# A change to a kernel

A Trainium2 kernel in raw Bass. Each change is traced through the code before it is run; then its result is given, and at the end why.

## The inputs

From the reference program:

~~~python
kernel_name = 'mk_gnn_resnorm_d2_gnn_r8_3d6af7'
~~~

The reference program's inputs, by name, type and shape:

~~~text
x: float32 [12500, 128]
src: int32 [400000]
dst: int32 [400000]
edge_attr_64: float32 [400000, 64]
L0_gnn_eps: float32 [1]
L0_gnn_W1: float32 [128, 128]
L0_gnn_b1: float32 [128]
L0_gnn_W2: float32 [128, 128]
L0_gnn_b2: float32 [128]
L1_gnn_W1: float32 [320, 128]
L1_gnn_b1: float32 [128]
L1_gnn_ln_g: float32 [128]
L1_gnn_ln_b: float32 [128]
L1_gnn_W2: float32 [128, 128]
L1_gnn_b2: float32 [128]
L1_gnn_gate_w: float32 [64, 1]
L1_gnn_gate_b: float32 [1]
L1_gnn_W_ih: float32 [384, 128]
L1_gnn_b_ih: float32 [384]
L1_gnn_W_hh: float32 [384, 128]
L1_gnn_b_hh: float32 [384]
~~~

## The kernel

This version passes the check below. Parts that the changes do not touch are left out, as marked.

~~~python
import concourse.bass as bass
from concourse import mybir
from contextlib import ExitStack
F32 = mybir.dt.float32
I32 = mybir.dt.int32
ALU = mybir.AluOpType
ACT = mybir.ActivationFunctionType
AX = mybir.AxisListType
P = 128
J = 5
G = P * J
W = 32
U = 4
WIDE = 256
LN_EPS = 1e-5
def kernel_body(nc, x, src, dst, edge_attr_64, L0_gnn_eps, L0_gnn_W1, L0_gnn_b1, L0_gnn_W2, L0_gnn_b2,
                    L1_gnn_W1, L1_gnn_b1, L1_gnn_ln_g, L1_gnn_ln_b, L1_gnn_W2, L1_gnn_b2, L1_gnn_gate_w,
                    L1_gnn_gate_b, L1_gnn_W_ih, L1_gnn_b_ih, L1_gnn_W_hh, L1_gnn_b_hh, out):
# ... lines 19 to 36 stand in the diff
    src_v = src.rearrange("(t p j) -> t p j", p=P, j=J)
    dst_v = dst.rearrange("(t p j) -> t p j", p=P, j=J)
    ef_v = edge_attr_64.rearrange("(t p j) d -> t p j d", p=P, j=J)
    with ExitStack() as ctx:
        def sb(name, shape, dt=F32):
            return ctx.enter_context(nc.sbuf_tensor(name, shape, dt))
        def ps(name, shape):
# ... lines 44 to 58 stand in the diff
        drel = sb("drel", [P, U, J])
        rings = sb("rings", [P, U * J * D + U * J * C])
        Gx = rings[:, 0:U * J * D].rearrange("p (u j d) -> p u j d", u=U, j=J)
        Ce = rings[:, U * J * D:].rearrange("p (u j c) -> p u j c", u=U, j=J)
        CTx = sb("CTx", [P, 2 * J * P])
        CT = CTx[0:C, :].rearrange("c (s e) -> c s e", s=2)
# ... lines 65 to 77 left out
        Sg = sb("Sg", [P, 2, J, W])
        msg = sb("msg", [P, 2, J, M])
# ... lines 80 to 87 stand in the diff
        b1c = sb("b1c", [P, 1])
# ... lines 89 to 96 left out
        lnb_c = sb("lnb_c", [P, 1])
# ... lines 98 to 139 stand in the diff
                s[name] = sem(name)
            return s[name]
        class Step:
            def __init__(self, static, i=None):
                self.static, self.i = static, i
            def back(self, lag):
                return Step(self.static - lag, self.i)
# ... lines 147 to 153 left out
            def lap(self):
                return self.static // U if self.i is None else self.i + self.static // U
            def since(self, first):
                return self.i is not None or self.static >= first
            def within(self, count):
                return self.i is not None or 0 <= self.static < count
        def turns(eng, count, lag, body, top=None, peel=2 * U):
# ... lines 161 to 171 left out
        def settled(eng):
            eng.sem_inc(S("settled"), 1)
# ... lines 174 to 176 left out
        def bases(eng, regs, t):
            eng.load(regs, base_i[0:1, bass.ds(t.t + OFF, U)])
# ... lines 179 to 186 stand in the diff
            @property
            def rows(self):
                return N - (NT - 1) * R if self.last else R
        def due(t, lag):
            b = t.back(lag)
            if b.slot or (b.i is None and not 0 <= b.lap < NT):
                return None
            return Tile(b.lap, b.i is None and b.lap == 0, b.i is None and b.lap == NT - 1)
        def tiles(eng, body):
            body(Tile(0, True, False))
# ... lines 197 to 210 stand in the diff
            return v.rearrange("(a d) -> a d", a=1)
# ... lines 212 to 231 left out
        def _(sp):
# ... lines 233 to 240 left out
            def load_group(layer, t):
                if t.since(U):
                    sp.wait_ge(S(f"gathered{layer}_{t.slot}"), t.lap * (16 * J))
                sp.dma_start(idx[:, t.slot, :], src_v[t.t, :, :]).then_inc(S(f"idx{layer}_{t.slot}"), 16)
                if t.since(U):
                    sp.wait_ge(S(f"onehot{layer}"), t.t - (U - 1))
                sp.dma_start(dsti[:, t.slot, :], dst_v[t.t, :, :]).then_inc(S(f"dst{layer}_{t.slot}"), 16)
# ... lines 248 to 271 left out
            with sp.Else():
# ... lines 273 to 276 left out
                def body(q):
                    load_x(q, xa, "xa_loaded", "x_turned")
                    load_x(q, xr, "xr_loaded", "z_made")
                    store_x1(q)
                    store_pq(q)
# ... lines 282 to 329 stand in the diff
            pool.iota(share_i[:, :], pattern=[[R // U, T]], base=0, channel_multiplier=0).then_inc(S("iota_made"), 1)
            pool.memset(ones[:, :], 1.0).then_inc(S("ones_made"), 1)
            pool.wait_ge(S("ones_made"), 1)
            pool.affine_select(out=ident[:, :], in_=ones[:, :], compare_op=ALU.is_equal, fill=0.0, base=0,
                               pattern=[[1, P]], channel_multiplier=-1).then_inc(S("ident_made"), 1)
            general = flag(pool)
            def gather(to, table, index, name):
                settled(pool)
                for j in range(J):
                    pool.indirect_dma_start(to[:, j, :], None, table,
                                            bass.IndirectOffsetOnAxis(ap=index[:, j:j + 1], axis=0)).then_inc(S(name), 16)
# ... lines 341 to 344 left out
                    def body(t, _):
                        pool.wait_ge(S(f"idx{layer}_{t.slot}"), (t.lap + 1) * 16)
                        if t.since(U):
                            pool.wait_ge(S("h_added" if layer else "sums_made0"), t.t - (U - 1))
                        gather(Gx[:, t.slot], table, idx[:, t.slot], f"gathered{layer}_{t.slot}")
# ... lines 350 to 357 left out
        def _(pe):
# ... lines 359 to 362 left out
            for a in range(0, T, 512):
                n = min(512, T - a)
                mm = pe.matmul(cp[:, a:a + n], ones[0:1, :], base_f[0:1, a:a + n], start=True, stop=True)
            mm.then_inc(S("base_spread"), 1)
            pe.wait_ge(S("consts"), 16 * len(consts))
            for a in range(2):
                for k in range(3):
                    mm = pe.transpose(hp[a][:, k * P:(k + 1) * P], Wg[:, a, k, :], ident[:, :])
# ... lines 371 to 373 left out
            def window_sums(layer, t):
# ... lines 375 to 379 left out
                for j in range(J):
                    if layer:
                        mm = pe.matmul(up[0:W, 0:M], Sg[:, t.slot % 2, j, :], msg[:, t.slot % 2, j, :],
# ... lines 383 to 444 left out
            with pe.Else():
                with pe.Fori(0, T) as t:
                    with pe.Fori(0, NW) as w:
                        pe.wait_ge(S("g_gathered0"), (t + 1) * (16 * J))
                        pe.wait_ge(S("g_wide0"), t * NW + w + 1)
                        for j in range(J):
                            mm = pe.matmul(cp[:, 0:WIDE], Gx[:, 0, j, :], wide[:, j, :], start=(j == 0), stop=(j == J - 1))
                        mm.then_inc(S("g_sums0"), 1)
                pe.wait_ge(S("g_summed0"), T + 1)
                def body(q):
                    turn_x(q)
                    hidden(q)
                    mlp(q)
                    turn_x1(q)
# ... lines 459 to 472 stand in the diff
                    if c.within(T):
                        pe.wait_ge(S("tile_copied"), c.t + 1)
                        pe.wait_ge(S(f"win_{c.slot}"), (c.lap + 1) * 16)
                        if c.since(2):
                            pe.wait_ge(S("h_added"), c.t - 1)
                            pe.wait_ge(S("ge_made"), c.t - 1)
                        for j in range(J):
# ... lines 480 to 502 stand in the diff
                            pe.matmul(cp[:, 0:WIDE], msg[:, 0, j, 0:D], wide[:, j, :], start=(j == 0), stop=(j == J - 1))
# ... lines 504 to 536 stand in the diff
            def copy_sums(layer, t):
                act.wait_ge(S(f"sums_made{layer}"), t.t + 1)
                if t.since(1):
                    act.wait_ge(S(f"sums_turned{layer}"), t.t)
                n = M if layer else D
                act.activation(Us[:, 0:n], up[0:W, 0:n], ACT.Copy).then_inc(S(f"sums_copied{layer}"), 1)
# ... lines 543 to 566 left out
            with act.Else():
                def body(q):
                    relu(q)
# ... lines 570 to 578 stand in the diff
                                       hp[k][:, HS[lo]:HS[lo] + (hi - lo) * (D + 1)].rearrange("p (j f) -> p j f", f=D + 1)[:, :, D:D + 1],
                                       ACT.Exp, scale=-1.0, bias=gbias[:, 1:2])
                a.then_inc(S(name), 1)
            def guess(k, sums, logs, name, n):
                for j in range(J):
                    a = act.activation(sq[:, j, :], h[:, k, j, :], ACT.Square, accum_out=ss[:, k, j:j + 1])
                a.then_inc(S(sums), 1)
                act.wait_ge(S(sums), n)
# ... lines 587 to 592 stand in the diff
                    b, c = t.back(1), t.back(3)
                    if c.within(T):
                        act.wait_ge(S("h_made"), c.t + 1)
                        if c.since(2):
                            act.wait_ge(S("msg_made"), c.t - 1)
# ... lines 598 to 653 stand in the diff
            v.tensor_reduce(fl[0:FR, 1:2], relv, AX.XY, ALU.min).then_inc(S("rel"), 1)
            v.wait_ge(S("rel"), 2)
            v.tensor_scalar(fl[0:FR, 3:4], fl[0:FR, 0:1], float(-(W - 1)), None, ALU.add).then_inc(S("rel"), 1)
            v.wait_ge(S("rel"), 3)
            v.scalar_tensor_tensor(fl[0:FR, 2:3], fl[0:FR, 1:2], -1.0, fl[0:FR, 3:4], ALU.mult, ALU.max).then_inc(S("range_rows"), 1)
            v.wait_ge(S("base_loaded"), 16)
            v.tensor_copy(base_f[:, :], base_i[0:1, OFF:OFF + T]).then_inc(S("base_float"), 1)
            v.wait_ge(S("range_row"), 1)
            v.wait_ge(S("iota_made"), 2)
            v.tensor_copy(share[:, :], share_i[:, :]).then_inc(S("rel"), 1)
# ... lines 664 to 683 left out
            def step(ins):
                steps[0] += 1
                ins.then_inc(S("tables"), 1)
            def after():
                v.wait_ge(S("tables"), steps[0])
# ... lines 689 to 729 left out
                    v.wait_ge(S("tile_turned" if layer else "sums_made0"), t.t - (U - 1))
# ... lines 731 to 810 left out
            regs = [v.alloc_register(f"dve_base{k}") for k in range(U)]
# ... lines 812 to 829 left out
            with v.Else():
# ... lines 831 to 836 left out
                def body(q):
                    y(q)
                    z(q)
                    x1_rows(q)
                    pq_rows(q)
# ... lines 842 to 873 stand in the diff
                v.tensor_scalar(g1[:, k, :], ge[:, k, :], 1.0, None, ALU.add).then_inc(S(name), 1)
            def newton_b(k, name):
                v.tensor_tensor(rc[:, k, :], ra[:, k, :], rb[:, k, :], ALU.mult)
                v.reciprocal(gate[:, k, :], g1[:, k, :]).then_inc(S(name), 1)
            def newton_c(k, name):
                v.scalar_tensor_tensor(r1[:, k, :], rc[:, k, :], 1.5, r0[:, k, :], ALU.add, ALU.mult).then_inc(S(name), 1)
# ... lines 880 to 886 stand in the diff
                lo, hi = ((0, 3), (3, J))[part]
# ... lines 888 to 895 stand in the diff
                    if d.within(T):
                        k = d.slot % 2
                        v.wait_ge(S("r0_made"), d.t + 1)
                        newton_a(k, "newton_a")
                    if c.within(T):
                        v.wait_ge(S("h_made"), c.t + 1)
                        v.wait_ge(S("ge_made"), c.t + 1)
                        v.wait_ge(S(f"gathered1_{c.slot}"), (c.lap + 1) * (16 * J))
                        if c.since(2):
                            v.wait_ge(S("scaled"), c.t - 1)
                        add_rows(hp[c.slot % 2], c.slot % 2, Gx[:, c.slot], 0)
                    if d.within(T):
                        v.wait_ge(S("newton_a"), d.t + 1)
# ... lines 909 to 914 stand in the diff
                        if d.since(2):
# ... lines 916 to 1001 stand in the diff
def kernel(**inputs):
# ... lines 1003 to 1016 left out
~~~

## The check

Each version is built for the chip and then run in the instruction-level simulator with its race detector on. The run must end, and the outputs must be finite and agree with the reference within bounds. A version can fail by a data race, a semaphore race, a deadlock, NaN or inf, wrong values, a read of memory that it has not written, or a refusal by the build. The simulator fills memory that was never written with NaN and refuses most reads of bytes that still belong to an earlier tile.

## Change 1, to the kernel above

~~~diff
--- before.py
+++ after.py
@@ -19,18 +19,16 @@
     N, D = x.shape
     E, ED = edge_attr_64.shape
     T = E // G
-    NB = -(-N // P)
-    NC = NB // 2
     R = N * U // T
     NT = -(-N // R)
-    NW = -(-NB * P // WIDE)
-    NPAD = NW * WIDE
+    NW = -(-N // WIDE)
+    NPAD = max(NW * WIDE, NT * R)
     C = ED + W
     M = D + 1
     FR, FG = 125, T // 125
     OFF = 1
     SLACK = 5
-    assert D == P and T * G == E and FR * FG == T and NB % 2 == 0 and R * T == N * U and R <= P
+    assert D == P and T * G == E and FR * FG == T and R * T == N * U and R <= P and N - 1 + W <= NT * R
     X1D = nc.dram_tensor("x1_rows", [NT * R, D], F32, kind="Internal").ap()
     PD = nc.dram_tensor("P_rows", [NT * R, D], F32, kind="Internal").ap()
     QD = nc.dram_tensor("Q_rows", [NT * R, D], F32, kind="Internal").ap()
@@ -44,15 +42,12 @@
             return ctx.enter_context(nc.psum_tensor(name, shape, F32))
         def sem(name):
             return ctx.enter_context(nc.semaphore(name))
-        aggT = sb("aggT", [P, max(NPAD, NT * R)])
+        aggT = sb("aggT", [P, NPAD])
         gsum = sb("gsum", [1, NPAD])
-        nodes = sb("nodes", [P, max(NB, 98), D])
+        scratch = sb("scratch", [P, 12256])
         base_bc = sb("base_bc", [P, T])
         base_i = sb("base_i", [1, T + OFF], I32)
-        mean = sb("mean", [P, NB])
-        rstd = sb("rstd", [P, NB])
-        rtmp = sb("rtmp", [P, NB])
-        rvar = sb("rvar", [P, NB])
+        rtmp = sb("rtmp", [1, 4])
         idx = sb("idx", [P, U, J], I32)
         idx2 = sb("idx2", [P, J], I32)
         dsti = sb("dsti", [P, U, J], I32)
@@ -80,8 +75,7 @@
         Us = sb("Us", [W, M])
         ident = sb("ident", [P, P])
         ones = sb("ones", [P, P])
-        nodes_flat = nodes[:, :, :].rearrange("p b d -> p (b d)")
-        iota_i = nodes_flat[:, 12000:12000 + WIDE].bitcast(I32)
+        iota_i = scratch[:, 12000:12000 + WIDE].bitcast(I32)
         iota = sb("iota", [P, WIDE])
         W1 = sb("W1", [P, D])
         W2 = sb("W2", [P, D])
@@ -98,42 +92,41 @@
         V2 = sb("V2", [P, D])
         b2row = sb("b2row", [1, 2, D])
         gbias = sb("gbias", [P, 2])
-        Wg = nodes_flat[:, 8000:8000 + 6 * D].rearrange("p (a c d) -> p a c d", a=2, c=3)
+        Wg = scratch[:, 8000:8000 + 6 * D].rearrange("p (a c d) -> p a c d", a=2, c=3)
         WgT = sb("WgT", [P, 2, 3 * D])
-        bi = nodes_flat[:, 9000:9000 + 3 * D]
-        bh = nodes_flat[:, 10000:10000 + 3 * D]
-        b1bc = nodes_flat[:, 6000:6000 + D]
-        b_bc = nodes_flat[:, 6200:6200 + D]
-        Wab = nodes_flat[:, 6400:6400 + 2 * D].rearrange("p (a d) -> p a d", a=2)
-        base_f = nodes_flat[0:1, 7000:7000 + T]
-        share_i = nodes_flat[0:1, 11000:11000 + T].bitcast(I32)
-        share = nodes_flat[0:1, 3300:3300 + T]
+        bi = scratch[:, 9000:9000 + 3 * D]
+        bh = scratch[:, 10000:10000 + 3 * D]
+        b1bc = scratch[:, 6000:6000 + D]
+        b_bc = scratch[:, 6200:6200 + D]
+        Wab = scratch[:, 6400:6400 + 2 * D].rearrange("p (a d) -> p a d", a=2)
+        base_f = scratch[0:1, 7000:7000 + T]
+        share_i = scratch[0:1, 11000:11000 + T].bitcast(I32)
+        share = scratch[0:1, 3300:3300 + T]
         gb = sb("gb", [P, 4 * D])
         fl = sb("fl", [P, 4])
         fl_i = sb("fl_i", [1, 2], I32)
         epsc = sb("epsc", [P, 1])
         zeros = sb("zeros", [P, R])
-        xb = Gx[:, :, 0:2, :]
-        xm = CTx[:, 0:8 * P].rearrange("p (s a n) -> p s a n", s=2, a=2)
-        gin = rings[:, 0:2048].rearrange("p (s a f) -> p s a f", s=2, a=2)
-        rz = rings[:, 2048:3072].rearrange("p (s a f) -> p s a f", s=2, a=2)
         wide = rings[:, 2 * J * D:2 * J * D + J * WIDE].rearrange("p (j w) -> p j w", j=J)
         assert J * WIDE <= 2 * J * D
-        bn = rings[:, 3100:3100 + NB * 6].rearrange("p (b k) -> p b k", k=6)
-        assert 3100 + NB * 6 <= 3712
-        x1s = rings[:, 3712:3712 + 4 * D].rearrange("p (s a d) -> p s a d", s=2, a=2)
         h_flat = h[:, :, :, :].rearrange("p s j d -> p (s j d)")
         xa, xr, zt, x1t = (h_flat[0:R, k * D:(k + 1) * D] for k in range(4))
         yT, hT, x1T = (h_flat[:, 4 * D + k * R:4 * D + (k + 1) * R] for k in range(3))
         PQ = h_flat[0:R, 6 * D:8 * D]
         st = h_flat[0:R, 8 * D:8 * D + 16]
         assert 3 * R <= 2 * D
-        nn = h_flat[:, 0:4 * D].rearrange("p (s a d) -> p s a d", s=2, a=2)
-        dd = h_flat[:, 4 * D:8 * D].rearrange("p (s a d) -> p s a d", s=2, a=2)
+        xa1, xr1, nn, t1, zd, z2t, ot = (scratch[0:R, k * D:(k + 1) * D] for k in range(7))
+        rz = scratch[0:R, 7 * D:9 * D]
+        xm = scratch[:, 9 * D:9 * D + 2 * R]
+        sq1 = scratch[0:R, 11 * D:11 * D + 16]
         hp = [ps(f"hp{i}", [P, 1024]) for i in range(2)]
         cp = ps("cp", [P, 1024])
         up = ps("up", [P, 512])
         vp = ps("vp", [P, 512])
+        xm_ps = up[:, 3 * P:3 * P + 2 * R] if 3 * P + 2 * R <= 512 else up[:, 512 - 2 * R:512]
+        assert 512 - 2 * R >= M and (J - 4) * P + 2 * D <= 512 and 2 * W + 2 * D <= 512
+        rz_ps = cp[0:R, J * P:J * P + 2 * D]
+        n_ps = vp[0:R, 2 * W:2 * W + 2 * D]
         s = {}
         def S(name):
             if name not in s:
@@ -179,8 +172,6 @@
             return [eng.snap(r, min_val=0, max_val=N - 1) for r in regs]
         def one_base(eng, t):
             return eng.value_load(base_i[0:1, t.t + OFF:t.t + OFF + 1], min_val=0, max_val=N - 1)
-        def blocks(t):
-            return bass.ds(t.t * 2, 2)
         class Tile:
             def __init__(self, n, first, last):
                 self.n, self.first, self.last = n, first, last
@@ -197,14 +188,12 @@
             with eng.Fori(1, NT - 1) as n:
                 body(Tile(n, False, False))
             body(Tile(NT - 1, False, True))
-        def cols(t):
-            return bass.ds(t.t * (2 * P), 2 * P)
         def hslots(k):
             return [512 * (j // 3) + (D + 1) * (j % 3) for j in range(J)]
         Y0 = (U - 1) + 4 + SLACK
-        LAG0, LAG1 = Y0 + 7, 8
-        PEEL0 = -(-LAG0 // U) * U
-        NPEEL = 4
+        Y1 = Y0 + 4
+        LAG0, LAG1 = Y0 + 6, Y1 + 9
+        PEEL0, PEEL1 = -(-LAG0 // U) * U, -(-LAG1 // U) * U
         HS = hslots(0)
         consts = []
         def row(v):
@@ -282,48 +271,46 @@
                 tiles(sp, body)
             sp.wait_ge(S("x1_stored"), 16 * NT)
             sp.wait_ge(S("pq_stored"), 32 * NT)
-            XB = 7
-            assert NB % XB == 0 and XB <= 2 * U
-            def load_x1(k):
-                n = NB // XB
-                sp.dma_start(nodes[:, k * n:(k + 1) * n, :],
-                             X1D[k * n * P:(k + 1) * n * P, :].rearrange("(b p) d -> p b d", p=P)).then_inc(S("x1_back"), 16)
+            def load_x1(q, to, name, used):
+                if not q.first:
+                    sp.wait_ge(S(used), q.n)
+                sp.dma_start(to, X1D[bass.ds(q.n * R, R), :]).then_inc(S(name), 16)
+            def store_out(q):
+                sp.wait_ge(S("out_made"), q.n + 1)
+                sp.dma_start(out[bass.ds(q.n * R, q.rows), :], ot[0:q.rows, :]).then_inc(S("out_stored"), 16)
             with sp.If(general == 0):
                 def body(t, base):
-                    if not t.within(T):
-                        return
-                    load_group(1, t)
-                    if t.since(U):
-                        sp.wait_ge(S("tile_turned"), t.t - (U - 1))
-                    sp.dma_start(Ce[:, t.slot, :, 0:ED], ef_v[t.t, :, :, :]).then_inc(S(f"ef_{t.slot}"), 16)
-                    if t.since(U):
-                        sp.wait_ge(S("h_made"), t.t - (U - 1))
-                    if base is None:
-                        base = one_base(sp, t)
-                    sp.dma_start(rhs[ED:C, t.slot, 0:D], QD[bass.ds(base, W), :]).then_inc(S(f"win_{t.slot}"), 16)
-                    if t.i is None and t.static < XB:
-                        load_x1(t.static)
+                    if t.within(T):
+                        load_group(1, t)
+                        if t.since(U):
+                            sp.wait_ge(S("tile_turned"), t.t - (U - 1))
+                        sp.dma_start(Ce[:, t.slot, :, 0:ED], ef_v[t.t, :, :, :]).then_inc(S(f"ef_{t.slot}"), 16)
+                        if t.since(U):
+                            sp.wait_ge(S("h_made"), t.t - (U - 1))
+                        if base is None:
+                            base = one_base(sp, t)
+                        sp.dma_start(rhs[ED:C, t.slot, 0:D], QD[bass.ds(base, W), :]).then_inc(S(f"win_{t.slot}"), 16)
+                    if due(t, Y1 - 2):
+                        load_x1(due(t, Y1 - 2), xa1, "xa1_loaded", "xm_mm")
+                    if due(t, Y1 + 4):
+                        load_x1(due(t, Y1 + 4), xr1, "xr1_loaded", "z2_made")
+                    if due(t, Y1 + 9):
+                        store_out(due(t, Y1 + 9))
                 regs = [sp.alloc_register(f"sp_base{k}") for k in range(U)]
-                turns(sp, T, 0, body, top=lambda t: bases(sp, regs, t))
+                turns(sp, T, LAG1, body, top=lambda t: bases(sp, regs, t), peel=PEEL1)
             with sp.Else():
-                for k in range(XB):
-                    load_x1(k)
                 with sp.Fori(0, T) as t:
                     sp.wait_ge(S("g_summed1"), t + 1)
                     sp.dma_start(idx[:, 0, :], src_v[t, :, :]).then_inc(S("g_idx1"), 16)
                     sp.dma_start(dsti[:, 0, :], dst_v[t, :, :]).then_inc(S("g_idx1"), 16)
                     sp.dma_start(idx2[:, :], dst_v[t, :, :]).then_inc(S("g_idx1"), 16)
                     sp.dma_start(Ce[:, 3, :, 0:ED], ef_v[t, :, :, :]).then_inc(S("g_idx1"), 16)
-            def body(t, _):
-                sp.wait_ge(S("out_made"), t.t + 1)
-                last = t.i is None and t.static == NC - 1
-                for a in range(2):
-                    n = min(P, N - (NC - 1) * 2 * P - a * P) if last else P
-                    sp.dma_start(out[bass.ds(t.t * (2 * P) + a * P, n), :],
-                                 xb[0:n, t.slot, a, :]).then_inc(S(f"stored_{t.slot}"), 16)
-            turns(sp, NC, 0, body, peel=NPEEL)
-            for k in range(U):
-                sp.wait_ge(S(f"stored_{k}"), 32 * len(range(k, NC, U)))
+                def body(q):
+                    load_x1(q, xa1, "xa1_loaded", "xm_mm")
+                    load_x1(q, xr1, "xr1_loaded", "z2_made")
+                    store_out(q)
+                tiles(sp, body)
+            sp.wait_ge(S("out_stored"), 16 * NT)
         @block.gpsimd
         def _(pool):
             pool.iota(iota_i[:, :], pattern=[[1, WIDE]], base=0, channel_multiplier=0).then_inc(S("iota_made"), 1)
@@ -459,14 +446,47 @@
                     pq(q)
                 tiles(pe, body)
             pe.wait_ge(S("pq_made"), NT)
+            def mix(q):
+                pe.wait_ge(S("xa1_loaded"), (q.n + 1) * 16)
+                if not q.first:
+                    pe.wait_ge(S("xm_copied"), q.n)
+                settled(pe)
+                pe.transpose(xm_ps[:, 0:R], xa1, ident[0:R, 0:R])
+                at = bass.ds(q.n * R, R)
+                pe.matmul(xm_ps[:, R:2 * R], V2[:, :], aggT[:, at], start=True, stop=False)
+                pe.matmul(xm_ps[:, R:2 * R], b2row[0:1, 1, :], gsum[0:1, at], start=False, stop=True).then_inc(S("xm_mm"), 1)
+            def gru_rz(q):
+                pe.wait_ge(S("xm_copied"), q.n + 1)
+                if not q.first:
+                    pe.wait_ge(S("rz_clamped"), q.n)
+                settled(pe)
+                pe.matmul(rz_ps, ones[0:1, 0:R], gb[0:1, 0:2 * D], start=True, stop=False)
+                pe.matmul(rz_ps, xm[:, R:2 * R], WgT[:, 0, 0:2 * D], start=False, stop=False)
+                pe.matmul(rz_ps, xm[:, 0:R], WgT[:, 1, 0:2 * D], start=False, stop=True).then_inc(S("rz_mm"), 1)
+            def gru_n(q):
+                pe.wait_ge(S("xm_copied"), q.n + 1)
+                if not q.first:
+                    pe.wait_ge(S("n_in"), q.n)
+                settled(pe)
+                for k, a in ((0, R), (1, 0)):
+                    to = n_ps[:, k * D:(k + 1) * D]
+                    pe.matmul(to, ones[0:1, 0:R], gb[0:1, (2 + k) * D:(3 + k) * D], start=True, stop=False)
+                    mm = pe.matmul(to, xm[:, a:a + R], WgT[:, k, 2 * D:3 * D], start=False, stop=True)
+                mm.then_inc(S("n_mm"), 1)
             with pe.If(general == 0):
                 def body(t, _):
                     b, c = t.back(1), t.back(2)
+                    if due(t, Y1 + 2):
+                        if b.within(T + 1):
+                            pe.wait_ge(S("tile_copied"), b.t)
+                        gru_rz(due(t, Y1 + 2))
                     if b.within(T):
                         pe.wait_ge(S("onehot1"), b.t + 1)
                         pe.wait_ge(S(f"ef_{b.slot}"), (b.lap + 1) * 16)
                         if b.since(1):
                             pe.wait_ge(S("tile_copied"), b.t)
+                        if due(t, Y1 + 3):
+                            pe.wait_ge(S("rz_clamped"), due(t, Y1 + 3).n + 1)
                         for j in range(J):
                             mm = pe.transpose(cp[0:C, j * P:(j + 1) * P], Ce[:, b.slot, j, :], ident[:, :])
                         mm.then_inc(S("tile_turned"), 1)
@@ -480,23 +500,36 @@
                             mm = pe.matmul(hp[c.slot % 2][:, HS[j]:HS[j] + D + 1], CT[:, c.slot % 2, j * P:(j + 1) * P],
                                            rhs[:, c.slot, :], start=True, stop=True)
                         mm.then_inc(S("h_made"), 1)
+                    if due(t, Y1 + 4):
+                        pe.wait_ge(S("n_in"), due(t, Y1 + 4).n + 1)
                     if t.back(6).within(T):
                         turn_sums(1, t.back(6))
+                    if due(t, Y1 + 3):
+                        if t.back(7).within(T):
+                            pe.wait_ge(S("added1"), t.back(7).t + 1)
+                        gru_n(due(t, Y1 + 3))
+                    if due(t, Y1 + 1):
+                        pe.wait_ge(S("xm_copied"), due(t, Y1 + 1).n + 1)
+                    if due(t, Y1):
+                        pe.wait_ge(S("added1"), t.t - 7 if t.i is not None else min(t.static - 7, T))
+                        if t.back(6).within(T):
+                            pe.wait_ge(S("sums_copied1"), t.back(6).t + 1)
+                        mix(due(t, Y1))
                     if t.back(5).within(T):
                         window_sums(1, t.back(5))
-                turns(pe, T, LAG1, body)
+                turns(pe, T, LAG1, body, peel=PEEL1)
             with pe.Else():
                 with pe.Fori(0, T) as t:
                     pe.wait_ge(S("g_idx1"), (t + 1) * 64)
                     settled(pe)
                     for j in range(J):
                         mm = pe.transpose(cp[0:ED, j * P:(j + 1) * P], Ce[:, 3, j, 0:ED], ident[:, :])
-                    mm.then_inc(S("g_turned"), 1)
-                    pe.wait_ge(S("g_copied"), t + 1)
+                    mm.then_inc(S("tile_turned"), 1)
+                    pe.wait_ge(S("tile_copied"), t + 1)
                     for j in range(J):
                         mm = pe.matmul(hp[0][:, HS[j]:HS[j] + D + 1], CT[0:ED, 0, j * P:(j + 1) * P],
                                        rhs[0:ED, 0, :], start=True, stop=True)
-                    mm.then_inc(S("g_h_made"), 1)
+                    mm.then_inc(S("h_made"), 1)
                     with pe.Fori(0, NW) as w:
                         pe.wait_ge(S("g_wide1"), t * NW + w + 1)
                         for j in range(J):
@@ -504,33 +537,12 @@
                         for j in range(J):
                             mm = pe.matmul(cp[0:1, 512:512 + WIDE], msg[:, 0, j, D:M], wide[:, j, :], start=(j == 0), stop=(j == J - 1))
                         mm.then_inc(S("g_sums1"), 1)
-            pe.wait_ge(S("layer1_summed"), 1)
-            def body(t, _):
-                if t.within(NC):
-                    if t.since(2):
-                        pe.wait_ge(S("xm_copied"), t.t - 1)
-                    pe.wait_ge(S("x1_placed"), t.t + 1)
-                    o = 512 * (t.slot % 2)
-                    for a in range(2):
-                        pe.transpose(cp[:, o + a * P:o + (a + 1) * P], x1s[:, t.slot % 2, a, :], ident[:, :])
-                    pe.matmul(cp[:, o + 2 * P:o + 4 * P], V2[:, :], aggT[:, cols(t)], start=True, stop=False)
-                    pe.matmul(cp[:, o + 2 * P:o + 4 * P], b2row[0:1, 1, :], gsum[0:1, cols(t)],
-                              start=False, stop=True).then_inc(S("xm_mm"), 1)
-                b = t.back(1)
-                if b.within(NC):
-                    pe.wait_ge(S("xm_copied"), b.t + 1)
-                    if b.since(2):
-                        pe.wait_ge(S("gin_made"), b.t - 1)
-                    for a in range(2):
-                        to = hp[b.slot % 2][:, 512 * a:512 * (a + 1)]
-                        x1T = xm[:, b.slot % 2, 0, a * P:(a + 1) * P]
-                        mT = xm[:, b.slot % 2, 1, a * P:(a + 1) * P]
-                        pe.matmul(to[:, 0:2 * D], mT, WgT[:, 0, 0:2 * D], start=True, stop=False)
-                        pe.matmul(to[:, 0:2 * D], x1T, WgT[:, 1, 0:2 * D], start=False, stop=True)
-                        pe.matmul(to[:, 2 * D:3 * D], mT, WgT[:, 0, 2 * D:3 * D], start=True, stop=True)
-                        mm = pe.matmul(to[:, 3 * D:4 * D], x1T, WgT[:, 1, 2 * D:3 * D], start=True, stop=True)
-                    mm.then_inc(S("gru_mm"), 1)
-            turns(pe, NC, 2, body, peel=NPEEL)
+                pe.wait_ge(S("g_summed1"), T + 1)
+                def body(q):
+                    mix(q)
+                    gru_rz(q)
+                    gru_n(q)
+                tiles(pe, body)
         @block.scalar
         def _(act):
             general = flag(act)
@@ -570,9 +582,6 @@
                     root(q)
                     copy_x1T(q)
                 tiles(act, body)
-            def std(n):
-                act.wait_ge(S("var_made"), n)
-                act.activation(rtmp[:, :], rvar[:, :], ACT.Sqrt).then_inc(S("std_made"), 1)
             def gate_exp(k, name):
                 for lo, hi in ((0, 3), (3, J)):
                     a = act.activation(ge[:, k, lo:hi].unsqueeze(2),
@@ -587,6 +596,26 @@
                 act.activation(lnv[:, k, :], ss[:, k, :], ACT.Ln, scale=1.0 / D, bias=epsc[:, 0:1]).then_inc(S(logs), 1)
                 act.wait_ge(S(logs), n)
                 act.activation(r0[:, k, :], lnv[:, k, :], ACT.Exp, scale=-0.5).then_inc(S(name), 1)
+            def copy_xm(q):
+                act.wait_ge(S("xm_mm"), q.n + 1)
+                if not q.first:
+                    act.wait_ge(S("rz_mm"), q.n)
+                    act.wait_ge(S("n_mm"), q.n)
+                act.activation(xm, xm_ps, ACT.Copy).then_inc(S("xm_copied"), 1)
+            def rz_exp(q):
+                act.wait_ge(S("rz_clamped"), q.n + 1)
+                act.activation(rz, rz, ACT.Exp, scale=-1.0).then_inc(S("rz_exp"), 1)
+                yield
+            def n_exp(q):
+                act.wait_ge(S("n_clamped"), q.n + 1)
+                act.activation(nn, nn, ACT.Exp, scale=2.0).then_inc(S("n_exp"), 1)
+                yield
+            def guess_out(q):
+                act.wait_ge(S("var_z2"), q.n + 1)
+                act.activation(sq1[:, 9:10], sq1[:, 8:9], ACT.Ln).then_inc(S("z2_log"), 1)
+                yield
+                act.wait_ge(S("z2_log"), q.n + 1)
+                act.activation(sq1[:, 10:11], sq1[:, 9:10], ACT.Exp, scale=-0.5).then_inc(S("z2_guess"), 1)
             act.preload_act_table_set("natural_log_exp_and_others")
             with act.If(general == 0):
                 def body(t, _):
@@ -598,56 +627,50 @@
                         gate_exp(c.slot % 2, "ge_made")
                     if t.back(6).within(T):
                         copy_sums(1, t.back(6))
+                    if due(t, Y1 + 1):
+                        if t.back(6).within(T):
+                            act.wait_ge(S("sums_made1"), t.back(6).t + 1)
+                        copy_xm(due(t, Y1 + 1))
                     if b.within(T):
                         act.wait_ge(S("tile_turned"), b.t + 1)
                         if b.since(2):
                             act.wait_ge(S("h_made"), b.t - 1)
                         act.activation(CT[:, b.slot % 2, :], cp[0:C, 0:J * P], ACT.Copy).then_inc(S("tile_copied"), 1)
+                    part = iter(())
+                    if due(t, Y1 + 3):
+                        part = rz_exp(due(t, Y1 + 3))
+                    if due(t, Y1 + 5):
+                        part = n_exp(due(t, Y1 + 5))
+                    if due(t, Y1 + 7):
+                        part = guess_out(due(t, Y1 + 7))
+                    next(part, None)
                     if c.within(T):
                         act.wait_ge(S("h_added"), c.t + 1)
                         if c.since(1):
                             act.wait_ge(S("squares"), c.t)
                         guess(c.slot % 2, "squares", "logs", "r0_made", c.t + 1)
-                turns(act, T, LAG1, body)
+                    for _ in part:
+                        pass
+                turns(act, T, LAG1, body, peel=PEEL1)
             with act.Else():
                 with act.Fori(0, T) as t:
-                    act.wait_ge(S("g_turned"), t + 1)
-                    act.activation(CT[0:ED, 0, :], cp[0:ED, 0:J * P], ACT.Copy).then_inc(S("g_copied"), 1)
-                    act.wait_ge(S("g_h_made"), t + 1)
-                    gate_exp(0, "g_ge_made")
-                    act.wait_ge(S("g_h_added"), t + 1)
-                    guess(0, "g_squares", "g_logs", "g_r0_made", t + 1)
-            act.wait_ge(S("layer1_summed"), 1)
-            act.wait_ge(S("x1_back"), 16 * (7))
-            def body(t, _):
-                if t.within(NC):
-                    k = t.slot % 2
-                    if t.since(2):
-                        act.wait_ge(S("xm_mm"), t.t - 1)
-                    act.activation(x1s[:, k], nodes[:, blocks(t), :], ACT.Copy).then_inc(S("x1_placed"), 1)
-                    act.wait_ge(S("xm_mm"), t.t + 1)
-                    if t.since(2):
-                        act.wait_ge(S("gru_mm"), t.t - 1)
-                    act.activation(xm[:, k], cp[:, 512 * k:512 * (k + 1)].rearrange("p (a n) -> p a n", a=2), ACT.Copy).then_inc(S("xm_copied"), 1)
-                b = t.back(2)
-                if b.within(NC):
-                    k = b.slot % 2
-                    act.wait_ge(S("gin_made"), b.t + 1)
-                    if b.since(2):
-                        act.wait_ge(S("z2_made"), b.t - 1)
-                    act.activation(rz[:, k], gin[:, k, :, 0:2 * D], ACT.Sigmoid).then_inc(S("rz_made"), 1)
-                c = t.back(3)
-                if c.within(NC):
-                    k = c.slot % 2
-                    act.wait_ge(S("n_in"), c.t + 1)
-                    act.activation(nn[:, k], nn[:, k], ACT.Tanh).then_inc(S("n_made"), 1)
-            turns(act, NC, 4, body, peel=NPEEL)
-            std(1)
+                    act.wait_ge(S("tile_turned"), t + 1)
+                    act.activation(CT[0:ED, 0, :], cp[0:ED, 0:J * P], ACT.Copy).then_inc(S("tile_copied"), 1)
+                    act.wait_ge(S("h_made"), t + 1)
+                    gate_exp(0, "ge_made")
+                    act.wait_ge(S("h_added"), t + 1)
+                    guess(0, "squares", "logs", "r0_made", t + 1)
+                def body(q):
+                    copy_xm(q)
+                    for part in (rz_exp, n_exp, guess_out):
+                        for _ in part(q):
+                            pass
+                tiles(act, body)
         @block.vector
         def _(v):
             v.wait_ge(S("dst_all"), 16)
             allv = aggT[0:FR, 0:FG * G].bitcast(I32).rearrange("p (g f) -> p g f", f=G)
-            relv = nodes[:, :, :].rearrange("p b d -> p (b d)")[0:FR, 0:FG * G].rearrange("p (g f) -> p g f", f=G)
+            relv = scratch[0:FR, 0:FG * G].rearrange("p (g f) -> p g f", f=G)
             v.tensor_tensor(relv, allv, allv[:, :, 0:1].to_broadcast([FR, FG, G]), ALU.subtract).then_inc(S("rel"), 1)
             v.wait_ge(S("rel"), 1)
             v.tensor_reduce(fl[0:FR, 0:1], relv, AX.XY, ALU.max)
@@ -842,32 +865,6 @@
                 tiles(v, body)
             v.wait_ge(S("sums_cleared"), NT)
             v.wait_ge(S("pq_stored"), 32 * NT)
-            def rows_stats(t, made):
-                v.wait_ge(S(made), t.t + 1)
-                settled(v)
-                for a in range(2):
-                    b = v.bn_stats(bn[:, bass.ds(t.t * 2 + a, 1), :], nodes[:, bass.ds(t.t * 2 + a, 1), :])
-                b.then_inc(S(made + "_stats"), 1)
-            def all_rstd(n, made):
-                v.wait_ge(S(made + "_stats"), NC)
-                v.tensor_tensor(mean[:, :], bn[:, :, 1], bn[:, :, 4], ALU.add)
-                v.tensor_tensor(rtmp[:, :], bn[:, :, 1], bn[:, :, 4], ALU.subtract)
-                step(v.tensor_tensor(rvar[:, :], bn[:, :, 2], bn[:, :, 5], ALU.add))
-                after()
-                v.tensor_scalar(mean[:, :], mean[:, :], 0.5, None, ALU.mult)
-                v.scalar_tensor_tensor(rstd[:, :], rtmp[:, :], 0.25, rtmp[:, :], ALU.mult, ALU.mult)
-                step(v.tensor_scalar(rvar[:, :], rvar[:, :], 1.0 / D, LN_EPS, ALU.mult, ALU.add))
-                after()
-                v.tensor_tensor(rvar[:, :], rvar[:, :], rstd[:, :], ALU.add).then_inc(S("var_made"), 1)
-                v.wait_ge(S("std_made"), n)
-                step(v.reciprocal(rstd[:, :], rtmp[:, :]))
-                after()
-                step(v.tensor_tensor(rtmp[:, :], rstd[:, :], rstd[:, :], ALU.mult))
-                after()
-                step(v.scalar_tensor_tensor(rtmp[:, :], rtmp[:, :], -0.5, rvar[:, :], ALU.mult, ALU.mult))
-                after()
-                step(v.scalar_tensor_tensor(rstd[:, :], rtmp[:, :], 1.5, rstd[:, :], ALU.add, ALU.mult))
-                after()
             def newton_a(k, name):
                 v.tensor_tensor(ra[:, k, :], r0[:, k, :], r0[:, k, :], ALU.mult)
                 v.tensor_scalar(rb[:, k, :], ss[:, k, :], -0.5 / D, -0.5 * LN_EPS, ALU.mult, ALU.add)
@@ -880,7 +877,9 @@
             def scaled(k, name):
                 for j in range(J):
                     a = v.scalar_tensor_tensor(msg[:, k, j, 0:D], h[:, k, j, :], r1[:, k, j:j + 1], g_bc[:, :], ALU.mult, ALU.mult)
-                a.then_inc(S(name), 1)
+                    if j == J - 1:
+                        a.then_inc(S(name), 1)
+                    yield
             def clipped(k, name):
                 v.tensor_tensor(msg[:, k, :, 0:D], msg[:, k, :, 0:D], nb_bc[:, None, :].to_broadcast([P, J, D]), ALU.max).then_inc(S(name), 1)
             def add_rows(to, k, rows, part):
@@ -888,8 +887,86 @@
                 return v.tensor_tensor(h[:, k, lo:hi, :],
                                        to[:, HS[lo]:HS[lo] + (hi - lo) * (D + 1)].rearrange("p (j f) -> p j f", f=D + 1)[:, :, 0:D],
                                        rows[:, lo:hi, :], ALU.add)
+            def clamp_rz(q):
+                v.wait_ge(S("rz_mm"), q.n + 1)
+                if not q.first:
+                    v.wait_ge(S("z2_made"), q.n)
+                v.tensor_scalar(rz, rz_ps, -80.0, None, ALU.max).then_inc(S("rz_clamped"), 1)
+            def n_rows(q):
+                v.wait_ge(S("rz_exp"), q.n + 1)
+                v.tensor_scalar(rz, rz, 1.0, None, ALU.add).then_inc(S("rz_plus"), 1)
+                yield
+                v.wait_ge(S("rz_plus"), q.n + 1)
+                v.reciprocal(rz, rz).then_inc(S("rz_made"), 1)
+                yield
+                v.wait_ge(S("n_mm"), q.n + 1)
+                v.wait_ge(S("rz_made"), q.n + 1)
+                if not q.first:
+                    v.wait_ge(S("t1_made"), q.n)
+                v.tensor_tensor(nn, rz[:, 0:D], n_ps[:, D:2 * D], ALU.mult).then_inc(S("rh"), 1)
+                yield
+                v.wait_ge(S("rh"), q.n + 1)
+                v.tensor_tensor(nn, nn, n_ps[:, 0:D], ALU.add).then_inc(S("n_in"), 1)
+                yield
+                v.wait_ge(S("n_in"), q.n + 1)
+                v.tensor_scalar(nn, nn, 40.0, None, ALU.min).then_inc(S("n_clamped"), 1)
+            def z2_rows(q):
+                v.wait_ge(S("n_exp"), q.n + 1)
+                v.tensor_scalar(nn, nn, 1.0, None, ALU.add).then_inc(S("n_plus"), 1)
+                yield
+                v.wait_ge(S("n_plus"), q.n + 1)
+                v.reciprocal(nn, nn).then_inc(S("n_made"), 1)
+                yield
+                v.wait_ge(S("n_made"), q.n + 1)
+                v.wait_ge(S("xr1_loaded"), (q.n + 1) * 16)
+                v.scalar_tensor_tensor(t1, nn, 2.0, xr1, ALU.mult, ALU.add).then_inc(S("t1_made"), 1)
+                yield
+                v.wait_ge(S("t1_made"), q.n + 1)
+                v.scalar_tensor_tensor(zd, t1, -1.0, rz[:, D:2 * D], ALU.add, ALU.mult)
+                v.scalar_tensor_tensor(z2t, xr1, 2.0, t1, ALU.mult, ALU.subtract).then_inc(S("zd_made"), 1)
+                yield
+                v.wait_ge(S("zd_made"), q.n + 1)
+                v.scalar_tensor_tensor(z2t, z2t, 1.0, zd, ALU.add, ALU.add).then_inc(S("z2_made"), 1)
+                yield
+                v.wait_ge(S("z2_made"), q.n + 1)
+                settled(v)
+                v.bn_stats(sq1[:, 0:6], z2t).then_inc(S("z2_stats"), 1)
+                yield
+                v.wait_ge(S("z2_stats"), q.n + 1)
+                v.tensor_tensor(sq1[:, 6:7], sq1[:, 1:2], sq1[:, 4:5], ALU.add)
+                v.tensor_tensor(sq1[:, 7:8], sq1[:, 1:2], sq1[:, 4:5], ALU.subtract)
+                v.tensor_tensor(sq1[:, 8:9], sq1[:, 2:3], sq1[:, 5:6], ALU.add).then_inc(S("z2_sums"), 1)
+                yield
+                v.wait_ge(S("z2_sums"), q.n + 1)
+                v.tensor_scalar(sq1[:, 6:7], sq1[:, 6:7], 0.5, None, ALU.mult)
+                v.scalar_tensor_tensor(sq1[:, 7:8], sq1[:, 7:8], 0.25, sq1[:, 7:8], ALU.mult, ALU.mult)
+                v.tensor_scalar(sq1[:, 8:9], sq1[:, 8:9], 1.0 / D, LN_EPS, ALU.mult, ALU.add).then_inc(S("z2_mean"), 1)
+                yield
+                v.wait_ge(S("z2_mean"), q.n + 1)
+                v.tensor_tensor(sq1[:, 8:9], sq1[:, 8:9], sq1[:, 7:8], ALU.add).then_inc(S("var_z2"), 1)
+            def out_rows(q):
+                v.wait_ge(S("z2_guess"), q.n + 1)
+                v.tensor_tensor(sq1[:, 11:12], sq1[:, 10:11], sq1[:, 10:11], ALU.mult).then_inc(S("z2_inv2"), 1)
+                yield
+                v.wait_ge(S("z2_inv2"), q.n + 1)
+                v.scalar_tensor_tensor(sq1[:, 12:13], sq1[:, 11:12], -0.5, sq1[:, 8:9], ALU.mult, ALU.mult).then_inc(S("z2_newton"), 1)
+                yield
+                v.wait_ge(S("z2_newton"), q.n + 1)
+                v.scalar_tensor_tensor(sq1[:, 13:14], sq1[:, 12:13], 1.5, sq1[:, 10:11], ALU.add, ALU.mult).then_inc(S("z2_rstd"), 1)
+                yield
+                v.wait_ge(S("z2_rstd"), q.n + 1)
+                if not q.first:
+                    v.wait_ge(S("out_stored"), q.n * 16)
+                v.tensor_scalar(ot, z2t, sq1[:, 6:7], sq1[:, 13:14], ALU.subtract, ALU.mult).then_inc(S("out_made"), 1)
             with v.If(general == 0):
                 def body(t, base):
+                    part = iter(())
+                    if due(t, Y1 + 4):
+                        part = n_rows(due(t, Y1 + 4))
+                    if due(t, Y1 + 6):
+                        part = z2_rows(due(t, Y1 + 6))
+                    if due(t, Y1 + 8):
+                        part = out_rows(due(t, Y1 + 8))
                     d, c, e = t.back(4), t.back(3), t.back(7)
                     first = onehot(1, t) if t.within(T) else iter(())
                     next(first, None)
@@ -909,6 +986,7 @@
                         newton_b(k, "newton_b")
                     if c.within(T):
                         add_rows(hp[c.slot % 2], c.slot % 2, Gx[:, c.slot], 1).then_inc(S("h_added"), 1)
+                    next(part, None)
                     if d.within(T):
                         v.wait_ge(S("newton_b"), d.t + 1)
                         newton_c(k, "newton_c")
@@ -916,86 +994,57 @@
                             v.wait_ge(S("sums_made1"), d.t - 1)
                         v.tensor_tensor(Sg[:, k], Ce[:, d.slot, :, ED:C], gate[:, k, :, None].to_broadcast([P, J, W]),
                                         ALU.mult).then_inc(S("Sg_made"), 1)
+                    next(part, None)
                     for _ in first:
                         pass
+                    next(part, None)
                     if d.within(T):
                         v.wait_ge(S("newton_c"), d.t + 1)
-                        scaled(k, "scaled")
+                        for _ in scaled(k, "scaled"):
+                            next(part, None)
                     if e.within(T):
                         add(1, e, base)
+                    if due(t, Y1 + 2):
+                        if t.back(1).within(T):
+                            v.wait_ge(S("tile_copied"), t.t)
+                        clamp_rz(due(t, Y1 + 2))
+                    for _ in part:
+                        pass
                     if d.within(T):
                         v.wait_ge(S("scaled"), d.t + 1)
                         clipped(k, "msg_made")
-                turns(v, T, LAG1, body, top=lambda t: bases(v, regs, t.back(7)))
-                v.wait_ge(S("added1"), T)
+                turns(v, T, LAG1, body, top=lambda t: bases(v, regs, t.back(7)), peel=PEEL1)
             with v.Else():
                 v.memset(fl[:, 0:1], 0.0).then_inc(S("g_summed1"), 1)
                 with v.Fori(0, T) as t:
-                    v.wait_ge(S("g_h_made"), t + 1)
-                    v.wait_ge(S("g_ge_made"), t + 1)
+                    v.wait_ge(S("h_made"), t + 1)
+                    v.wait_ge(S("ge_made"), t + 1)
                     v.wait_ge(S("g_gathered1"), (t + 1) * (32 * J))
                     v.wait_ge(S("g_summed1"), t + 1)
                     add_rows(hp[0], 0, Gx[:, 0], 0)
                     add_rows(hp[0], 0, Gx[:, 0], 1).then_inc(S("g_rows"), 1)
                     v.wait_ge(S("g_rows"), t + 1)
-                    v.tensor_tensor(h[:, 0], h[:, 0], Gx[:, 1], ALU.add).then_inc(S("g_h_added"), 1)
-                    v.wait_ge(S("g_r0_made"), t + 1)
-                    newton_a(0, "g_newton_a")
-                    v.wait_ge(S("g_newton_a"), t + 1)
-                    newton_b(0, "g_newton_b")
-                    v.wait_ge(S("g_newton_b"), t + 1)
-                    newton_c(0, "g_newton_c")
-                    v.wait_ge(S("g_newton_c"), t + 1)
-                    scaled(0, "g_scaled")
-                    v.wait_ge(S("g_scaled"), t + 1)
-                    clipped(0, "g_msg_made")
-                    v.wait_ge(S("g_msg_made"), t + 1)
+                    v.tensor_tensor(h[:, 0], h[:, 0], Gx[:, 1], ALU.add).then_inc(S("h_added"), 1)
+                    v.wait_ge(S("r0_made"), t + 1)
+                    newton_a(0, "newton_a")
+                    v.wait_ge(S("newton_a"), t + 1)
+                    newton_b(0, "newton_b")
+                    v.wait_ge(S("newton_b"), t + 1)
+                    newton_c(0, "newton_c")
+                    v.wait_ge(S("newton_c"), t + 1)
+                    for _ in scaled(0, "scaled"):
+                        pass
+                    v.wait_ge(S("scaled"), t + 1)
+                    clipped(0, "msg_made")
+                    v.wait_ge(S("msg_made"), t + 1)
                     add_wide(1, t)
                 v.wait_ge(S("g_summed1"), T + 1)
-            v.memset(fl[:, 0:1], 0.0).then_inc(S("layer1_summed"), 1)
-            v.wait_ge(S("layer1_summed"), 1)
-            def body(t, _):
-                b = t.back(1)
-                if b.within(NC):
-                    k = b.slot % 2
-                    v.wait_ge(S("gru_mm"), b.t + 1)
-                    if b.since(2):
-                        v.wait_ge(S("rz_made"), b.t - 1)
-                        v.wait_ge(S("n_in"), b.t - 1)
-                    v.tensor_tensor(gin[:, k], hp[k][:, :].rearrange("p (a f) -> p a f", a=2),
-                                    gb[:, None, :].to_broadcast([P, 2, 4 * D]), ALU.add).then_inc(S("gin_made"), 1)
-                c = t.back(2)
-                if c.within(NC):
-                    k = c.slot % 2
-                    v.wait_ge(S("rz_made"), c.t + 1)
-                    if c.since(2):
-                        v.wait_ge(S("z2_made"), c.t - 1)
-                    v.tensor_tensor(nn[:, k], rz[:, k, :, 0:D], gin[:, k, :, 3 * D:4 * D], ALU.mult).then_inc(S("rh"), 1)
-                d = t.back(3)
-                if d.within(NC):
-                    kd = d.slot % 2
-                    v.wait_ge(S("n_made"), d.t + 1)
-                    v.tensor_tensor(dd[:, kd], nodes[:, blocks(d), :], nn[:, kd], ALU.subtract).then_inc(S("d1"), 1)
-                if c.within(NC):
-                    v.wait_ge(S("rh"), c.t + 1)
-                    v.tensor_tensor(nn[:, k], nn[:, k], gin[:, k, :, 2 * D:3 * D], ALU.add).then_inc(S("n_in"), 1)
-                if d.within(NC):
-                    v.wait_ge(S("d1"), d.t + 1)
-                    v.tensor_tensor(dd[:, kd], dd[:, kd], rz[:, kd, :, D:2 * D], ALU.mult).then_inc(S("d2"), 1)
-                    v.tensor_tensor(nn[:, kd], nn[:, kd], nodes[:, blocks(d), :], ALU.add).then_inc(S("d3"), 1)
-                    v.wait_ge(S("d3"), d.t + 1)
-                    v.tensor_tensor(nodes[:, blocks(d), :], nn[:, kd], dd[:, kd], ALU.add).then_inc(S("z2_made"), 1)
-                    rows_stats(d, "z2_made")
-            turns(v, NC, 4, body, peel=NPEEL)
-            all_rstd(1, "z2_made")
-            def body(t, _):
-                if t.since(U):
-                    v.wait_ge(S(f"stored_{t.slot}"), t.lap * 32)
-                for a in range(2):
-                    b = bass.ds(t.t * 2 + a, 1)
-                    o = v.tensor_scalar(xb[:, t.slot, a:a + 1, :], nodes[:, b, :], mean[:, b], rstd[:, b], ALU.subtract, ALU.mult)
-                o.then_inc(S("out_made"), 1)
-            turns(v, NC, 0, body, peel=NPEEL)
+                def body(q):
+                    clamp_rz(q)
+                    for part in (n_rows, z2_rows, out_rows):
+                        for _ in part(q):
+                            pass
+                tiles(v, body)
 _INS = ['x', 'src', 'dst', 'edge_attr_64', 'L0_gnn_eps', 'L0_gnn_W1', 'L0_gnn_b1', 'L0_gnn_W2', 'L0_gnn_b2',
         'L1_gnn_W1', 'L1_gnn_b1', 'L1_gnn_ln_g', 'L1_gnn_ln_b', 'L1_gnn_W2', 'L1_gnn_b2', 'L1_gnn_gate_w',
         'L1_gnn_gate_b', 'L1_gnn_W_ih', 'L1_gnn_b_ih', 'L1_gnn_W_hh', 'L1_gnn_b_hh']
~~~

### Trace

1. Hunks in diff order.
 - Sizes: `NB`, `NC` go; `NPAD = max(NW * WIDE, NT * R)`; `nodes` becomes `scratch` [P, 12256]; `rtmp` becomes [1, 4].
 - Views: setup tables move to `scratch`; new `xa1, xr1, nn, t1, zd, z2t, ot, rz, xm, sq1`; PSUM views `xm_ps` in `up`, `rz_ps` in `cp`, `n_ps` in `vp`.
 - Schedule: `Y1 = Y0 + 4`, `LAG1 = Y1 + 9`, `PEEL1`.
 - SP: `load_x1` at Y1-2 and Y1+4, `store_out` at Y1+9; the separate store loop goes.
 - PE: `mix` at Y1, `gru_rz` at Y1+2, `gru_n` at Y1+3; the GRU loop goes.
 - ACT: `copy_xm` at Y1+1, then generators `rz_exp`, `n_exp`, `guess_out` at Y1+3, Y1+5, Y1+7.
 - DVE: `clamp_rz` at Y1+2, then generators `n_rows`, `z2_rows`, `out_rows` at Y1+4, Y1+6, Y1+8. The normalisation over all rows goes, and `scaled` becomes a generator.
 - General branches: `g_` names drop their prefix, and the tile body is run by `tiles`.

2. Views in `scratch`. The seven row views take columns 0 to 895, `rz` 896 to 1151, `xm` 1152 to 1152+2R, `sq1` 1408 to 1423. The kept assert `3 * R <= 2 * D` gives R <= 85, so `xm` ends by 1322, below `sq1`. Setup data there (`relv`) was read before layer 0, and SP loads `xa1` only after `sp.wait_ge(S("pq_stored"), 32 * NT)`. This is disjoint and ordered.

3. Arithmetic. `rz` becomes 1/(1+exp(-v)) with v clamped at -80. `nn` becomes 1/(1+exp(2v)) with v at most 40, so tanh is 1-2nn. `t1` = 2nn+x1, so `t1 - 1` is x1-n; `z2t` = 2x1-t1 = x1+n-1; adding 1 and `zd` gives x1+n+z(x1-n), the old formula. `gb` columns 2D:3D pair with the aggregate and 3D:4D with x1, as before. The Newton step on `sq1[:, 10:11]` is the standard one. The values are right where every stage runs.

4. Does `mix` read `aggT` before its sums are complete? Y0 = 3+4+5 = 12 and Y1 = 16. At turn 16 PE waits `added1` >= 9, so groups 0 to 8 are in; tile 0 owns groups 0 to 3 plus SLACK 5, which is 8. At a middle turn 16+4q the wait is 9+4q, which covers group 4q+8. The count agrees.

5. PSUM `up`. Before `mix` at turn 16 PE waits `sums_copied1` for group 10, so ACT is out of the bank. Group 11's `window_sums` follows on PE; `copy_xm` at turn 17 waits `sums_made1` for group 11, and PE at turn 17 waits `xm_copied` before its next `window_sums`. The bank is handed over each way.

6. PSUM `cp`. At turn 18 PE waits `tile_copied` >= 17, runs `gru_rz`, then transposes group 17. DVE's `clamp_rz` waits `rz_mm` and `tile_copied` >= 18, so ACT has left. PE at turn 19 waits `rz_clamped` >= 1 before writing `cp`. The Trainium skill's PSUM page says a start clears the whole bank's bits on the written quadrants; each accumulation here finishes before another start on the in-order PE, so nothing is lost.

7. PSUM `vp`. At turn 19 PE runs `turn_sums(1, 13)`, waits `added1` >= 13, then `gru_n`. Could DVE's add of group 13 read `vp` while `gru_n` writes? That add stands in DVE turn 20, after `n_rows(0)` has been advanced past `v.wait_ge(S("n_mm"), 1)`: three `next(part, None)` calls precede `scaled`, and the third makes that wait. PE turn 20 waits `n_in` >= 1 before `turn_sums`. Ordered for tile 0.

8. SP stores and loads. `load_x1` of tile q waits `xm_mm` >= q or `z2_made` >= q, and `ot` is rewritten only after `out_stored` >= 16q. Each semaphore therefore has one DMA in flight, and 16 marks full completion as the Trainium skill's DMA page requires.

9. The ACT generators, by hand. `due(t, lag)` yields a tile whenever t-lag is slot 0, meaning a multiple of U = 4, with its lap in 0..NT-1. (The line defining `slot` is left out; `lap` as `static // U` and the U-deep rings fix it as the remainder.)
 - Turn 19: `due(19, 19)` is tile 0 and `due(19, 23)` is None, so `part = rz_exp(0)`.
 - Turn 21: `n_exp(0)` alone.
 - Turn 23: `due(23, 19)` has b = 4, tile 1, so `part = rz_exp(tile 1)`. Then `due(23, 23)` has b = 0, tile 0, and `part = guess_out(tile 0)` replaces it.

 Are both run anywhere? The three tests are separate `if`s assigning one name, and only the final `part` meets `next(part, None)` and `for _ in part`. `rz_exp` contains a `yield`, so calling it emits no instruction. `rz_exp` of tile 1 is dropped, and the increment taking `S("rz_exp")` to 2 is never issued at that turn.

10. The DVE generators have the same clash. Y1+4 = 20 and Y1+8 = 24 share a residue mod 4. At turn 20 only `n_rows(0)` exists. At turn 24, `due(24, 20)` gives tile 1 and `part = n_rows(tile 1)`; then `due(24, 24)` gives tile 0 and `part = out_rows(tile 0)`. `n_rows` of tile 1 is dropped, and with it the `n_in` and `n_clamped` increments. Y1+6 has residue 2 and stands alone.

11. Who waits for them? PE turn 24: `if due(t, Y1 + 4): pe.wait_ge(S("n_in"), due(t, Y1 + 4).n + 1)` is a wait for `n_in` >= 2. Only `n_rows(0)` has incremented it, so it stands at 1. Later `n_rows` calls are overwritten in the same way at turns 28, 32 and so on while an older tile is in `out_rows`. The loop version has the same collision at its residue-0 turn. Only tile 0 escapes, as no earlier tile exists.
 ACT turn 25 likewise waits `n_clamped` >= 2 in `n_exp(1)`. PE stops at turn 24, so `sums_turned1` and `tile_turned` stop, and DVE and SP block behind them.

12. Could the general branch save the run? It calls `for part in (rz_exp, n_exp, guess_out)` fully for each tile and has no clash, but it is the fallback for inputs outside the windows. The inputs' ranges are not printed; the fast path is the one the schedule is built for.

13. Forecast. Steps 2 to 8 close the memory and bank handovers up to turn 23. The overwritten `part` in steps 9 to 11 is fixed when the program is built, so on every schedule PE waits for `n_in` >= 2 with no producer. A hang is expected first; wrong values are not reached because the run does not end.

Verdict before the run: it deadlocks (chance of passing: 4 in 100).

### Result

The version deadlocked.

~~~text
DeadlockException: Deadlock detected!
simulate(): machine quiescent with 6 timeline(s) still parked — deadlock:
  Core 0: PE waits for DVE, DVE waits for PE.
  The program has branches, so an instruction said to be still to come may never run.
  Core 0: PE is stuck at I-3085 (EventSemaphore, just before kernel.py:380): n_in (Sem196) is 1 and must be >= 2. DVE I-8138 (TensorTensor, kernel.py:909) would add 1, but comes 584 instructions after I-7084, where DVE is stuck; 2 more instructions would add to it.
  Core 0: DVE is stuck at I-7084 (TensorTensor, kernel.py:995): sums_made1 (Sem188) is 19 and must be >= 20. PE I-3103 (Matmult, kernel.py:369) would add 1, but comes 14 instructions after I-3085, where PE is stuck; 13 more instructions would add to it.
  Core 0: ACT is stuck at I-4440 (EventSemaphore, just before kernel.py:554): sums_made1 (Sem188) is 19 and must be >= 20. PE I-3103 (Matmult, kernel.py:369) would add 1, but comes 14 instructions after I-3085, where PE is stuck; 13 more instructions would add to it.
  Core 0: PL is stuck at I-1732 (RegisterAlu, just before kernel.py:326): idx1_3 (Sem139) is 96 and must be >= 112. SP I-935 (DMACopy, kernel.py:233) would add 16, but comes 1 instruction after I-933, where SP is stuck; 1 more instruction would add to it.
  Core 0: SP is stuck at I-933 (DMACopy, kernel.py:277): xm_mm (Sem151) is 2 and must be >= 3. PE I-3096 (Matmult, kernel.py:457) would add 1, but comes 8 instructions after I-3085, where PE is stuck; 9 more instructions would add to it.
~~~

## Trying a fix

Steps 9 to 11 found this: PE waits at turn 24 for `n_in` >= 2, but it is 1, because `part = out_rows(...)` replaced `n_rows` of tile 1. DVE and ACT need `sums_made1` >= 20 at turn 25. `clamp_rz` can likewise wait on an undrained `z2_rows` once `d` passes T.

~~~diff
--- before.py
+++ after.py
@@ -189,4 +189,7 @@
                 body(Tile(n, False, False))
             body(Tile(NT - 1, False, True))
+        def joined(*parts):
+            for p in parts:
+                yield from p
         def hslots(k):
             return [512 * (j // 3) + (D + 1) * (j % 3) for j in range(J)]
@@ -643,5 +646,5 @@
                         part = n_exp(due(t, Y1 + 5))
                     if due(t, Y1 + 7):
-                        part = guess_out(due(t, Y1 + 7))
+                        part = joined(part, guess_out(due(t, Y1 + 7)))
                     next(part, None)
                     if c.within(T):
@@ -967,5 +970,5 @@
                         part = z2_rows(due(t, Y1 + 6))
                     if due(t, Y1 + 8):
-                        part = out_rows(due(t, Y1 + 8))
+                        part = joined(part, out_rows(due(t, Y1 + 8)))
                     d, c, e = t.back(4), t.back(3), t.back(7)
                     first = onehot(1, t) if t.within(T) else iter(())
@@ -1005,10 +1008,10 @@
                     if e.within(T):
                         add(1, e, base)
+                    for _ in part:
+                        pass
                     if due(t, Y1 + 2):
                         if t.back(1).within(T):
                             v.wait_ge(S("tile_copied"), t.t)
                         clamp_rz(due(t, Y1 + 2))
-                    for _ in part:
-                        pass
                     if d.within(T):
                         v.wait_ge(S("scaled"), d.t + 1)
~~~

Joining runs both tiles' stages, the younger tile first, so the third `next` still waits for `n_mm` before `add`. Draining before `clamp_rz` issues `z2_made` even in tail turns without `scaled`, where only three stages precede the clamp. Neither order waits on a later turn. The remaining risk is an unordered PSUM `vp` or `up` access in the tail, or a fault in steady turns that never ran; the printed waits seem to cover these. Chance of passing: 84 in 100.

The patched version passed the check.

The run confirms that the joined generators and the earlier drain together pass the check; the patched version was not run on a chip. Joining cures the overwritten `part`, and every stage keeps its turn. Where `n_rows` and `out_rows` fall on one turn (residue 0), `out_rows` starts only in the fifth `next`; where `rz_exp` and `guess_out` do (residue 3), `guess_out` follows any `guess` of that turn. `clamp_rz` now follows the whole drain. No run tested that move alone.

## Why change 1 failed

The rule comes from the code: one name, `part`, is assigned by independent `if`s and only its last value is drained, while a replaced generator emits nothing. `due` yields a tile every U = 4 turns, so lags equal modulo 4 fall on one turn. Before the change the last stages were issued directly after the groups, with no pending generator, so no stage could displace another.

A chip would hang too on these inputs, because no instruction of the branch that runs would make the second increment.

The trace in hindsight. Steps 9 to 11 decided it and reached the true cause. Step 11 is false in "ACT turn 25 likewise waits `n_clamped` >= 2": ACT parks earlier in that turn, on `sums_made1` >= 20, likely in `copy_sums`. Its "DVE and SP block behind them" names `sums_turned1` and `tile_turned`; the message shows DVE on `sums_made1` and SP on `xm_mm` >= 3.

The result settles step 12: the fast branch ran. The loop claim in step 11 and the slot in step 9 rested on left-out lines. Step 1 is too broad in "`g_` names drop their prefix": `g_idx1`, `g_rows` and `g_summed1` keep it, and `g_turned` and `g_copied` became `tile_turned` and `tile_copied`; nothing in the verdict rests on it.

The trace missed a second fault, which no run showed: `clamp_rz(q)` waits `z2_made` >= q in the turn of `z2_rows(q-1)`. Once `d` is past T only three `next` calls precede it, while `z2_made` needs five, so DVE would wait on itself. The patched version drains first.

To carry over. When a software-pipelined body keeps one pending generator per turn, reduce the lag of every stage held in that name modulo the tile period, and check that no two share a residue, or that those which do are chained or drained separately. Check too, in the tail turns, that a wait does not precede the drain that satisfies it.
